# A change to a kernel

A Trainium2 kernel in raw Bass. Each change is traced through the code before it is run; then its result is given, and at the end why.

## The inputs

From the reference program:

~~~python
kernel_name = 'mk_cond_resid_d2_seqx_r8_1a7272'
~~~

The reference program's inputs, by name, type and shape:

~~~text
x: float32 [32, 32, 256]
cond_2048: float32 [32, 256]
L1_cond_ada_w: float32 [256, 1536]
L1_cond_ada_b: float32 [1536]
L1_cond_qkv_w: float32 [256, 6144]
L1_cond_qkv_b: float32 [6144]
L1_cond_out_w: float32 [2048, 256]
L1_cond_out_b: float32 [256]
L1_cond_ffn_w1: float32 [256, 1024]
L1_cond_ffn_b1: float32 [1024]
L1_cond_ffn_w2: float32 [1024, 256]
L1_cond_ffn_b2: float32 [256]
~~~

## The kernel

This version passes the check below.

~~~python
from contextlib import ExitStack
import concourse.bass as bass
from concourse import mybir
F32 = mybir.dt.float32
F32R = mybir.dt.float32r
ALU = mybir.AluOpType
ACT = mybir.ActivationFunctionType
AX_X = mybir.AxisListType.X
P = 128
HALVES = 2
EPS = 1e-6
def cond_resid_block_kernel(nc, x, cond, ada_w, ada_b, qkv_w, qkv_b, out_w, out_b,
                            ffn_w1, ffn_b1, ffn_w2, ffn_b2, out):
    B, T, C = x.shape
    TOK = B * T
    CT = C // P
    INNER = out_w.shape[0]
    NH = INNER // P
    GH = 4
    NG = NH // GH
    HT = TOK // HALVES
    HB = B // HALVES
    TG = HT // P
    QB = P // T
    MLP = ffn_w1.shape[1]
    MT = MLP // P
    ADA = ada_w.shape[1] // P
    SCALE = float(P) ** -0.5
    PIECE = 512
    UNIT_BANKS = 2 * GH + TG
    assert T == 32 and HT == PIECE and GH * P == PIECE and CT == 2 and MT == 8
    B_QKV, B_ADA = 0, 3 * NH
    B_OUT = B_ADA + ADA
    B_F1 = B_OUT + CT
    B_F2 = B_F1 + MT
    NBIAS = B_F2 + CT
    SHIFT1, SCALE1, GATE1, SHIFT2, SCALE2, GATE2 = range(6)
    ADA1 = 2 * CT
    PE_LAGS = [[0] + list(range(6, 17)), [0] + list(range(3, 18)), [0] + list(range(8, 16))]
    DVE_LAGS = [[j for j in range(1, T) if j not in lags] for lags in PE_LAGS]
    DIAG_LAGS = PE_LAGS[0] + sorted(set(PE_LAGS[1] + PE_LAGS[2]) - set(PE_LAGS[0]))
    ND = len(DIAG_LAGS) * CT
    DVE_STEPS = [sum(CT * (len(d) + 1) for d in DVE_LAGS[:n]) for n in range(4)]
    CHUNKS = [(0, HT // 2), (HT // 2, HT // 2), (HT, HT)]
    NC = len(CHUNKS)
    NORMS = CHUNKS + [(0, HT), (HT, HT)]
    with ExitStack() as ctx:
        def sb(name, shape, dt=F32):
            return ctx.enter_context(nc.sbuf_tensor(name, shape, dt))
        def sem(name):
            return ctx.enter_context(nc.semaphore(name))
        x0 = sb("x0", [P, CT, TOK])
        xc = sb("xc", [P, CT, TOK])
        x1h = sb("x1h", [P, CT, TOK], F32R)
        x1l = sb("x1l", [P, CT, TOK], F32R)
        yacc = sb("yacc", [P, CT, TOK])
        raw = sb("raw", [P, 8 * PIECE])
        wh = sb("wh", [P, 8 * PIECE], F32R)
        wl = sb("wl", [P, 8 * PIECE], F32R)
        pool = sb("pool", [P, 16 * PIECE])
        pt = sb("pt", [P, HALVES, TG, GH, P])
        oh = sb("oh", [P, GH, HT], F32R)
        ol = sb("ol", [P, GH, HT], F32R)
        sd = sb("sd", [P, PIECE])
        pe_ = sb("pexp", [P, PIECE])
        pn = sb("pnorm", [P, PIECE])
        ident = sb("ident", [P, P])
        ones = sb("ones", [P, P])
        rows = sb("rows", [NBIAS, P])
        crow = sb("crow", [B, C])
        bT = sb("bT", [P, NBIAS])
        condT = sb("condT", [P, CT, B])
        adaT = sb("adaT", [P, ADA, B])
        bg = sb("bg", [P, 3, GH])
        mx = sb("mx", [P, GH * TG])
        sm = sb("sm", [P, GH * TG])
        rc = sb("rc", [P, GH * TG])
        ve = sb("ve", [P, TG])
        rs = sb("rs", [P, TG])
        mhalf = sb("mhalf", [P, TG])
        with nc.sbuf_tensor("diag", [P, ND, P], F32) as diag, \
                nc.sbuf_tensor("adaw", [P, CT, ada_w.shape[1]], F32) as adaw:
            pass
        hh = sb("hh", [P, MT, HT], F32R)
        hl = sb("hl", [P, MT, HT], F32R)
        q_sb = pool[:, 0:2048].rearrange("p (h t) -> p h t", h=GH)
        k_sb = pool[:, 2048:4096].rearrange("p (h t) -> p h t", h=GH)
        v_sb = pool[:, 4096:8192].rearrange("p (s g n) -> p s g n", s=HALVES, g=TG)
        xtok = pool[:, 6144:8192].rearrange("p (n c) -> p n c", c=C)
        hf = q_sb
        sq2 = k_sb
        otok = v_sb
        banks = [ctx.enter_context(nc.psum_tensor(f"bank{i}", [P, 512], F32)) for i in range(8)]
        PB, S_BANK, OB, YB = banks[0:3], banks[3], banks[4:6], banks[6:8]
        s_x = [sem(f"x_chunk{n}_loaded") for n in range(NC)]
        s_row = [sem("cond_loaded"), sem("biases_loaded")]
        s_adaw = [sem("adaw_first_loaded"), sem("adaw_rest_loaded")]
        s_raw = [sem(f"raw_{n}_loaded") for n in ("q", "k", "v", "o")]
        s_const, s_id0, s_zero = sem("constants_set"), sem("ident_zeroed"), sem("pt_zeroed")
        s_condt, s_cond = sem("cond_transposed"), sem("cond_copied")
        s_bt, s_btc = sem("biases_transposed"), sem("biases_copied")
        s_bgfree, s_bg = sem("group_biases_free"), sem("group_biases_copied")
        s_xt = sem("x_transposed")
        s_xe = [sem(f"x_chunk{n}_copied") for n in range(NC)]
        s_diag = [sem("diagonals_by_scalar"), sem("diagonals_by_gpsimd")]
        s_cpe, s_cdve = sem("conv_pe_done"), sem("conv_dve_steps")
        s_adap, s_adat = sem("ada_product"), sem("ada_steps")
        s_in, s_mean, s_xm, s_sq = sem("ln_input"), sem("ln_mean"), sem("ln_centred"), sem("ln_squares")
        s_var, s_ve, s_rs, s_rb = sem("ln_var"), sem("ln_var_eps"), sem("ln_rstd"), sem("ln_rstd_spread")
        s_sc, s_mod, s_x1f = sem("ln_scaled"), sem("ln_normed"), sem("x1_full")
        s_hi, s_lo = sem("x1_high"), sem("x1_low")
        s_whi, s_wlo = sem("weights_high"), sem("weights_low")
        s_proj, s_ev = sem("projections"), sem("projections_copied")
        s_s, s_mx, s_sd, s_e = sem("scores"), sem("score_max"), sem("scores_less_max"), sem("exps")
        s_sum, s_rc, s_pn, s_pt = sem("exp_sums"), sem("sum_recips"), sem("probs"), sem("probs_transposed")
        s_pv, s_ohi, s_olo = sem("attn_out"), sem("attn_out_high"), sem("attn_out_low")
        s_y, s_ya = sem("out_proj"), sem("out_proj_added")
        s_res, s_xs, s_gt = sem("residual_gated"), sem("residuals_summed"), sem("ffn_gated")
        s_f1, s_hf, s_hhi = sem("ffn_hidden"), sem("gelu_done"), sem("hidden_high")
        s_hlo = (sem("hidden_low_even"), sem("hidden_low_odd"))
        s_f2, s_fin, s_ft = sem("ffn_out"), sem("result_ready"), sem("result_transposed")
        s_fe = (sem("result_copied_v"), sem("result_copied_a"))
        s_out = sem("stored")
        def part(t, ct, span):
            return t[:, ct, span[0]:span[0] + span[1]]
        def half(t, ct, n):
            return part(t, ct, (n * HT, HT))
        def by_batch(ap):
            return ap.rearrange("p (b t) -> p b t", t=T)
        def ada(chunk, ct, span):
            b0, nb = span[0] // T, span[1] // T
            return adaT[:, CT * chunk + ct, b0:b0 + nb].unsqueeze(2).to_broadcast([P, nb, T])
        def ln_in(n, ct):
            return part(xc if n < NC else yacc, ct, NORMS[n])
        def ln_c(n, ct):
            return part(yacc if n < NC else x0, ct, NORMS[n])
        def ln_sq(n, ct):
            if n < NC:
                return part(x0, ct, NORMS[n])
            return half(x0, ct, 1) if n == NC else sq2[:, ct, :]
        CONV_BANKS = [PB[0:2], YB, YB]
        STAT_BANK = [S_BANK, S_BANK, S_BANK, YB[0], OB[0]]
        RSTD_BANK = [S_BANK, S_BANK, S_BANK, S_BANK, OB[0]]
        ADA_PARTS = [(0, ADA1), (ADA1, 2 * ADA1), (2 * ADA1, ADA)]
        ADA_BANKS = [PB[2], YB[0], YB[1]]
        ADA_STEPS = [1, 3, 4]
        ALL, FRONT, BACK = slice(0, HT), slice(0, HT // 2), slice(HT // 2, HT)
        FFN2_PIECES = [(0, 0, YB[0][:, ALL], ALL), (0, 1, YB[1][:, ALL], ALL), (1, 0, YB[0][:, ALL], ALL),
                       (1, 1, YB[1][:, FRONT], FRONT), (1, 1, PB[0][:, FRONT], BACK)]
        x_v = x.rearrange("(n q) t c -> (q t) n c", q=QB)
        out_v = out.rearrange("(n q) t c -> (q t) n c", q=QB)
        qkv_v = qkv_w.rearrange("(k p) n -> p k n", p=P)
        block = ctx.enter_context(nc.Block())
        @block.sync
        def _(sp):
            def load_x(n):
                t0, nt = CHUNKS[n][0] // P, CHUNKS[n][1] // P
                sp.dma_start(xtok[:, t0:t0 + nt, :], x_v[:, t0:t0 + nt, :]).then_inc(s_x[n], 16)
            def load_adaw(i, c0, c1):
                sp.dma_start(adaw[:, :, c0:c1], ada_w.rearrange("(k p) n -> p k n", p=P)[:, :, c0:c1])\
                    .then_inc(s_adaw[i], 16)
            def load_group(hg):
                for i in range(3):
                    if not isinstance(hg, int):
                        sp.wait_ge(s_wlo, hg * 8 - 8 + 2 * i + 2)
                    sp.dma_start(raw[:, 1024 * i:1024 * (i + 1)].rearrange("p (k n) -> p k n", k=CT),
                                 qkv_v[:, :, bass.ds(hg * PIECE + i * INNER, PIECE)]).then_inc(s_raw[i], 16)
                if not isinstance(hg, int):
                    sp.wait_ge(s_wlo, hg * 8)
                sp.dma_start(raw[:, 3072:4096].rearrange("p (h n) -> p h n", h=GH),
                             out_w[bass.ds(hg * PIECE, PIECE), :].rearrange("(h p) n -> p h n", p=P))\
                    .then_inc(s_raw[3], 16)
            load_x(0)
            load_x(1)
            load_adaw(0, 0, ADA1 * P)
            load_x(2)
            for at, src in ((B_QKV, qkv_b), (B_ADA, ada_b), (B_OUT, out_b), (B_F1, ffn_b1), (B_F2, ffn_b2)):
                n = src.shape[0] // P
                sp.dma_start(rows[at:at + n, :], src.rearrange("(n p) -> n p", p=P)).then_inc(s_row[1], 16)
            load_group(0)
            load_adaw(1, ADA1 * P, ADA * P)
            with sp.Fori(1, NG) as hg:
                load_group(hg)
            w1_v = ffn_w1.rearrange("(k p) n -> p k n", p=P)
            w2_v = ffn_w2.rearrange("(k p) n -> p k n", p=P)
            for i in range(4):
                sp.wait_ge(s_wlo, 8 * (NG - 1) + 2 * i + 2)
                dst = raw[:, 1024 * i:1024 * (i + 1)]
                if i < 2:
                    sp.dma_start(dst, w1_v[:, i, :]).then_inc(s_raw[i], 16)
                else:
                    sp.dma_start(dst.rearrange("p (k n) -> p k n", k=4), w2_v[:, 4 * (i - 2):4 * (i - 1), :])\
                        .then_inc(s_raw[i], 16)
            for n in range(2 * HALVES):
                sp.wait_ge(s_fe[n % 2], n // 2 + 1)
                sp.dma_start(out_v[:, 2 * n:2 * n + 2, :],
                             otok[:, 0, n, :].rearrange("p (m c) -> p m c", c=C)).then_inc(s_out, 16)
            sp.wait_ge(s_out, 16 * 2 * HALVES)
        @block.gpsimd
        def _(g):
            g.memset(ident[:, :], 0.0).then_inc(s_id0, 1)
            g.wait_ge(s_id0, 1)
            g.affine_select(out=ident[:, :], in_=ident[:, :], compare_op=ALU.not_equal, fill=1.0,
                            base=0, pattern=[[-1, P]], channel_multiplier=1).then_inc(s_const, 1)
            g.memset(ones[:, :], 1.0 / C).then_inc(s_const, 1)
            g.memset(mhalf[:, :], -0.5).then_inc(s_const, 1)
            g.wait_ge(s_const, 3)
            g.wait_ge(s_cond, 1)
            for n in range(1, ND, 2):
                j, ct = DIAG_LAGS[n // CT], n % CT
                g.tensor_scalar(diag[:, n, :], ident[:, :], condT[:, ct, T - 1 - j:T - j], 0.0,
                                ALU.mult, ALU.add).then_inc(s_diag[1], 1)
            def low_parts(hg, pieces):
                for p in pieces:
                    cols = slice(PIECE * p, PIECE * (p + 1))
                    g.wait_ge(s_whi, hg * 8 + (p + 1))
                    g.tensor_tensor(wl[:, cols], raw[:, cols], wh[:, cols].bitcast(F32), ALU.subtract)\
                        .then_inc(s_wlo, 1)
            def rstd(n):
                nt = NORMS[n][1] // P
                g.wait_ge(s_ve, n + 1)
                g.tensor_tensor(rs[:, 0:nt], ve[:, 0:nt], mhalf[:, 0:nt], ALU.pow).then_inc(s_rs, 1)
            low_parts(0, range(0, 2))
            rstd(0)
            low_parts(0, range(2, 6))
            g.memset(pt[:, :, :, :, :], 0.0).then_inc(s_zero, 1)
            rstd(1)
            low_parts(0, range(6, 8))
            rstd(2)
            low_parts(1, range(0, 6))
            with g.Fori(1, NG - 1) as hg:
                low_parts(hg, range(6, 8))
                low_parts(hg + 1, range(0, 6))
            low_parts(NG - 1, range(6, 8))
            low_parts(NG, range(0, 4))
            rstd(3)
            low_parts(NG, range(4, 8))
            def hidden_low(n, m):
                g.wait_ge(s_hhi, MT * n + m + 1)
                g.tensor_tensor(hl[:, m, :], hf[:, m % 4, :], hh[:, m, :].bitcast(F32), ALU.subtract)\
                    .then_inc(s_hlo[0], 1)
            for m in (0, 2, 4):
                hidden_low(0, m)
            rstd(4)
            hidden_low(0, 6)
            for m in (0, 2, 4, 6):
                hidden_low(1, m)
        @block.scalar
        def _(a):
            a.dma_start(crow[:, :], cond).then_inc(s_row[0], 16)
            def high_parts(hg, pieces):
                first = isinstance(hg, int) and hg == 0
                for p in pieces:
                    cols = slice(PIECE * p, PIECE * (p + 1))
                    if p % 2 == 0:
                        a.wait_ge(s_raw[p // 2], hg * 16 + 16)
                        if not first:
                            if p < 6:
                                a.wait_ge(s_proj, hg * 24 - 8 + 4 * (p // 2))
                            else:
                                a.wait_ge(s_y, hg * 4)
                    a.activation(wh[:, cols], raw[:, cols], ACT.Copy).then_inc(s_whi, 1)
            a.wait_ge(s_const, 1)
            a.wait_ge(s_cond, 1)
            for n in range(0, ND, 2):
                j, ct = DIAG_LAGS[n // CT], n % CT
                a.activation(diag[:, n, :], ident[:, :], ACT.Copy,
                             scale=condT[:, ct, T - 1 - j:T - j]).then_inc(s_diag[0], 1)
                if n == 6:
                    a.wait_ge(s_xt, 2)
                    for c in range(CT):
                        a.activation(part(x0, c, CHUNKS[1]), OB[1][:, 256 * c:256 * (c + 1)], ACT.Copy)\
                            .then_inc(s_xe[1], 1)
            for ct in range(CT):
                a.wait_ge(s_xt, 3 + ct)
                a.activation(part(x0, ct, CHUNKS[2]), YB[ct][:, :], ACT.Copy).then_inc(s_xe[2], 1)
            def group_biases(hg, first, count):
                if not (isinstance(hg, int) and hg == 0):
                    if first == 0:
                        a.wait_ge(s_ev, hg * 24)
                    else:
                        a.wait_ge(s_ohi, hg * 8)
                    a.sem_inc(s_bgfree, 1)
                if isinstance(hg, int) and hg == 0:
                    a.wait_ge(s_btc, 1)
                src = bT[:, B_QKV:B_QKV + 3 * NH].rearrange("p (w g h) -> p w g h", w=3, g=NG)
                a.activation(bg[:, first:first + count, :], src[:, first:first + count, bass.ds(hg, 1), :]
                             .rearrange("p w g h -> p w (g h)"), ACT.Copy).then_inc(s_bg, 1)
            def squares(n):
                for ct in range(CT):
                    a.wait_ge(s_xm, CT * n + ct + 1)
                    a.activation(ln_sq(n, ct), ln_c(n, ct), ACT.Square).then_inc(s_sq, 1)
            def x1_high(n):
                for ct in range(CT):
                    a.wait_ge(s_x1f, CT * n + ct + 1)
                    a.activation(part(x1h, ct, NORMS[n]), ln_c(n, ct), ACT.Copy).then_inc(s_hi, 1)
            a.wait_ge(s_bt, 1)
            a.activation(bT[:, :], PB[2][:, 0:NBIAS], ACT.Copy).then_inc(s_btc, 1)
            high_parts(0, range(0, 2))
            squares(0)
            high_parts(0, range(2, 4))
            group_biases(0, 0, 3)
            high_parts(0, range(4, 5))
            x1_high(0)
            high_parts(0, range(5, 6))
            def evac(hg, u, j):
                a.wait_ge(s_proj, hg * 24 + (12 * u + j + 1))
                src = PB[j % 3][:, :]
                if j < 2 * GH:
                    dst = (q_sb if j < GH else k_sb)[:, j % GH, :]
                    a.activation(dst, src, ACT.Identity, bias=bg[:, j // GH, j % GH:j % GH + 1])\
                        .then_inc(s_ev, 1)
                else:
                    a.activation(v_sb[:, u, j - 2 * GH, :], src, ACT.Copy).then_inc(s_ev, 1)
            def evac_chunk(j):
                chunk, i = divmod(j, 6)
                t0, nt = CHUNKS[chunk]
                a.wait_ge(s_proj, j + 1)
                if i < 4:
                    for h in range(2):
                        head = 2 * (i % 2) + h
                        m = a.activation((q_sb if i < 2 else k_sb)[:, head, t0:t0 + nt],
                                         PB[j % 3][:, nt * h:nt * (h + 1)], ACT.Identity,
                                         bias=bg[:, i // 2, head:head + 1])
                    m.then_inc(s_ev, 1)
                else:
                    a.activation(v_sb[:, 0, t0 // P + i - 4, :], PB[j % 3][:, :], ACT.Copy).then_inc(s_ev, 1)
            def exps(hg, u):
                a.wait_ge(s_sd, hg * 2 + (u + 1))
                a.activation(pe_[:, :], sd[:, :], ACT.Exp, scale=SCALE).then_inc(s_e, 1)
            def o_high(hg, prev, heads):
                for h in heads:
                    a.wait_ge(s_pv, hg * 8 + (4 * prev + h + 1))
                    a.activation(oh[:, h, :], OB[h % 2][:, :], ACT.Identity,
                                 bias=bg[:, 2, h:h + 1]).then_inc(s_ohi, 1)
            def second_half(hg, last=False):
                for j in (5, 6, 7, 8):
                    evac(hg, 1, j)
                    if j == 5:
                        high_parts(hg + 1, range(0, 2))
                high_parts(hg + 1, range(2, 4))
                exps(hg, 1)
                evac(hg, 1, 9)
                evac(hg, 1, 10)
                if last:
                    squares(3)
                evac(hg, 1, 11)
                high_parts(hg + 1, range(4, 6))
            def group(hg, last=False):
                group_biases(hg, 0, 2)
                a.wait_ge(s_bg, hg * 2)
                for j in range(4):
                    evac(hg, 0, j)
                o_high(hg, -1, (0, 1))
                evac(hg, 0, 4)
                o_high(hg, -1, (2, 3))
                group_biases(hg, 2, 1)
                for j in (5, 6, 7, 8, 9):
                    evac(hg, 0, j)
                    if j == 7:
                        high_parts(hg, range(6, 8))
                exps(hg, 0)
                evac(hg, 0, 10)
                evac(hg, 0, 11)
                a.wait_ge(s_bg, hg * 2 + 1)
                for j in range(4):
                    evac(hg, 1, j)
                o_high(hg, 0, (0, 1))
                evac(hg, 1, 4)
                o_high(hg, 0, (2, 3))
                second_half(hg, last)
            a.wait_ge(s_bg, 1)
            for j in range(UNIT_BANKS):
                if j == UNIT_BANKS - 1:
                    exps(0, 0)
                evac_chunk(j)
                if j == 0:
                    squares(1)
                if j == 4:
                    x1_high(1)
            high_parts(0, range(6, 8))
            squares(2)
            o_high(0, 0, range(GH))
            x1_high(2)
            for j in range(5):
                evac(0, 1, j)
            second_half(0)
            with a.Fori(1, NG - 1) as hg:
                group(hg)
            group(NG - 1, last=True)
            o_high(NG, -1, (0, 1, 2))
            x1_high(3)
            o_high(NG, -1, (3,))
            high_parts(NG, range(6, 8))
            def hidden(n, m):
                a.wait_ge(s_f1, MT * n + m + 1)
                if MT * n + m >= 4:
                    a.wait_ge(s_hlo[m % 2], (MT * n + m - 4) // 2 + 1)
                a.activation(hf[:, m % 4, :], PB[m % 3][:, :], ACT.Gelu,
                             bias=bT[:, B_F1 + m:B_F1 + m + 1]).then_inc(s_hf, 1)
                a.wait_ge(s_hf, MT * n + m + 1)
                a.activation(hh[:, m, :], hf[:, m % 4, :], ACT.Copy).then_inc(s_hhi, 1)
            for m in range(MT):
                hidden(0, m)
                if m == 3:
                    squares(4)
            x1_high(4)
            for m in range(MT):
                hidden(1, m)
            for n in range(HALVES):
                a.wait_ge(s_ft, 2 * n + 2)
                a.activation(otok[:, 0, 2 * n + 1, :], OB[1][:, :], ACT.Copy).then_inc(s_fe[1], 1)
        @block.vector
        def _(v):
            v.wait_ge(s_condt, 1)
            v.tensor_copy(condT[:, :, :], S_BANK[:, 0:CT * B].rearrange("p (k b) -> p k b", k=CT))\
                .then_inc(s_cond, 1)
            v.wait_ge(s_xt, 1)
            for ct in range(CT):
                v.tensor_copy(part(x0, ct, CHUNKS[0]), OB[0][:, 256 * ct:256 * (ct + 1)]).then_inc(s_xe[0], 1)
            def conv(n, i0, i1):
                for i in range(i0, i1):
                    j = DVE_LAGS[n][i]
                    for ct in range(CT):
                        xs = by_batch(part(x0, ct, CHUNKS[n]))
                        acc = by_batch(part(xc, ct, CHUNKS[n]))
                        w = condT[:, ct, T - 1 - j:T - j]
                        if i == 0:
                            v.scalar_tensor_tensor(out=acc[:, :, j:], in0=xs[:, :, :T - j], scalar=w,
                                                   in1=xs[:, :, j:], op0=ALU.mult, op1=ALU.add).then_inc(s_cdve, 1)
                            v.tensor_copy(acc[:, :, 0:j], xs[:, :, 0:j]).then_inc(s_cdve, 1)
                        else:
                            v.wait_ge(s_cdve, DVE_STEPS[n] + (2 * (ct + 1) if i == 1 else CT * i + ct + 1))
                            v.scalar_tensor_tensor(out=acc[:, :, j:], in0=xs[:, :, :T - j], scalar=w,
                                                   in1=acc[:, :, j:], op0=ALU.mult, op1=ALU.add).then_inc(s_cdve, 1)
            def conv_sum(n):
                nt = CHUNKS[n][1]
                v.wait_ge(s_cdve, DVE_STEPS[n + 1])
                for ct in range(CT):
                    v.wait_ge(s_cpe, CT * n + ct + 1)
                    acc = part(xc, ct, CHUNKS[n])
                    v.tensor_tensor(acc, acc, CONV_BANKS[n][ct][:, 0:nt], ALU.add).then_inc(s_in, 1)
            def centre(n):
                v.wait_ge(s_mean, n + 1)
                v.wait_ge(s_in, CT * (n + 1))
                for ct in range(CT):
                    v.tensor_tensor(ln_c(n, ct), ln_in(n, ct), STAT_BANK[n][:, 0:NORMS[n][1]], ALU.subtract)\
                        .then_inc(s_xm, 1)
            def scale_up(n):
                for ct in range(CT):
                    v.wait_ge(s_sq, CT * n + ct + 1)
                    c = by_batch(ln_c(n, ct))
                    v.tensor_tensor(c, c, ada(SCALE1 if n < NC else SCALE2, ct, NORMS[n]), ALU.mult)\
                        .then_inc(s_sc, 1)
            def var_eps(n):
                nt = NORMS[n][1] // P
                v.wait_ge(s_var, n + 1)
                v.tensor_scalar(ve[:, 0:nt], STAT_BANK[n][:, 0:nt], EPS, None, ALU.add).then_inc(s_ve, 1)
            def norm(n):
                v.wait_ge(s_rb, n + 1)
                v.wait_ge(s_sc, CT * (n + 1))
                for ct in range(CT):
                    v.tensor_tensor(ln_c(n, ct), ln_c(n, ct), RSTD_BANK[n][:, 0:NORMS[n][1]], ALU.mult)\
                        .then_inc(s_mod, 1)
            def shift(n):
                for ct in range(CT):
                    v.wait_ge(s_mod, CT * n + ct + 1)
                    c = by_batch(ln_c(n, ct))
                    v.tensor_tensor(c, c, ada(SHIFT1 if n < NC else SHIFT2, ct, NORMS[n]), ALU.add)\
                        .then_inc(s_x1f, 1)
            def x1_low(n):
                for ct in range(CT):
                    v.wait_ge(s_hi, CT * n + ct + 1)
                    v.tensor_tensor(part(x1l, ct, NORMS[n]), ln_c(n, ct),
                                    part(x1h, ct, NORMS[n]).bitcast(F32), ALU.subtract).then_inc(s_lo, 1)
            def modulation(i):
                (m0, m1), n = ADA_PARTS[i], ADA_PARTS[i][1] - ADA_PARTS[i][0]
                v.wait_ge(s_adap, i + 1)
                v.tensor_tensor(adaT[:, m0:m1, :], ADA_BANKS[i][:, 0:n * B].rearrange("p (m b) -> p m b", b=B),
                                bT[:, B_ADA + m0:B_ADA + m1].unsqueeze(2).to_broadcast([P, n, B]),
                                ALU.add).then_inc(s_adat, 1)
            def one_plus(i, scale):
                v.wait_ge(s_adat, ADA_STEPS[i])
                sc = adaT[:, CT * scale:CT * (scale + 1), :]
                v.tensor_scalar(sc, sc, 1.0, None, ALU.add).then_inc(s_adat, 1)
                v.wait_ge(s_adat, ADA_STEPS[i] + 1)
            def softmax_front(hg, u):
                scores = S_BANK[:, :].rearrange("p (n k) -> p n k", k=T)
                v.wait_ge(s_s, hg * 2 + (u + 1))
                v.tensor_reduce(mx[:, :], scores, AX_X, ALU.max).then_inc(s_mx, 1)
                v.wait_ge(s_mx, hg * 2 + (u + 1))
                v.tensor_tensor(sd[:, :].rearrange("p (n k) -> p n k", k=T), scores,
                                mx[:, :].unsqueeze(2).to_broadcast([P, GH * TG, T]), ALU.subtract)\
                    .then_inc(s_sd, 1)
            def softmax_probs(hg, u):
                e3 = pe_[:, :].rearrange("p (n k) -> p n k", k=T)
                v.wait_ge(s_e, hg * 2 + (u + 1))
                v.tensor_reduce(sm[:, :], e3, AX_X, ALU.add).then_inc(s_sum, 1)
                v.wait_ge(s_sum, hg * 2 + (u + 1))
                v.reciprocal(rc[:, :], sm[:, :]).then_inc(s_rc, 1)
                v.wait_ge(s_rc, hg * 2 + (u + 1))
                v.tensor_tensor(pn[:, :].rearrange("p (n k) -> p n k", k=T), e3,
                                rc[:, :].unsqueeze(2).to_broadcast([P, GH * TG, T]), ALU.mult)\
                    .then_inc(s_pn, 1)
            def softmax_transpose(hg, u):
                v.wait_ge(s_pn, hg * 2 + (u + 1))
                for b in range(QB):
                    rows_b = slice(T * b, T * (b + 1))
                    dst = pt[rows_b, u, :, :, T * b:T * (b + 1)].rearrange("p g h q -> p (g h) q")
                    v.transpose(dst, pn[rows_b, :].rearrange("p (n k) -> p n k", k=T)).then_inc(s_pt, 1)
            def softmax_back(hg, u):
                softmax_probs(hg, u)
                softmax_transpose(hg, u)
            def o_low(hg, prev, heads):
                group = hg if prev >= 0 else hg - 1
                for h in heads:
                    v.wait_ge(s_ohi, hg * 8 + (4 * prev + h + 1))
                    v.scalar_tensor_tensor(out=ol[:, h, :], in0=OB[h % 2][:, :],
                                           scalar=bT[:, bass.ds(group * GH + (2 * NH + h), 1)],
                                           in1=oh[:, h, :].bitcast(F32), op0=ALU.add, op1=ALU.subtract)\
                        .then_inc(s_olo, 1)
            def add_y(hg, prev, first=False):
                hn = prev % 2
                for ct in range(CT):
                    v.wait_ge(s_y, hg * 4 + (2 * prev + ct + 1))
                    if first:
                        v.tensor_copy(half(yacc, ct, hn), YB[ct][:, :]).then_inc(s_ya, 1)
                    else:
                        v.wait_ge(s_ya, hg * 4 + (2 * prev + ct - 3))
                        v.tensor_tensor(half(yacc, ct, hn), half(yacc, ct, hn), YB[ct][:, :], ALU.add)\
                            .then_inc(s_ya, 1)
            def unit(hg, u, first_y=False):
                o_low(hg, u - 1, range(GH))
                add_y(hg, u - 1, first_y)
                softmax_front(hg, u)
                softmax_back(hg, u)
            v.wait_ge(s_cond, 1)
            v.wait_ge(s_xe[0], CT)
            conv(0, 0, len(DVE_LAGS[0]))
            conv_sum(0)
            centre(0)
            v.wait_ge(s_btc, 1)
            modulation(0)
            one_plus(0, SCALE1)
            v.wait_ge(s_xe[1], CT)
            conv(1, 0, 1)
            var_eps(0)
            scale_up(0)
            conv(1, 1, 3)
            norm(0)
            shift(0)
            conv(1, 3, 5)
            x1_low(0)
            conv(1, 5, len(DVE_LAGS[1]))
            conv_sum(1)
            v.wait_ge(s_xe[2], CT)
            conv(2, 0, 1)
            centre(1)
            conv(2, 1, 2)
            scale_up(1)
            var_eps(1)
            conv(2, 2, 4)
            norm(1)
            shift(1)
            conv(2, 4, 5)
            x1_low(1)
            conv(2, 5, len(DVE_LAGS[2]))
            softmax_front(0, 0)
            softmax_probs(0, 0)
            v.wait_ge(s_zero, 1)
            softmax_transpose(0, 0)
            conv_sum(2)
            centre(2)
            o_low(0, 0, (0, 1))
            scale_up(2)
            var_eps(2)
            o_low(0, 0, (2,))
            norm(2)
            shift(2)
            o_low(0, 0, (3,))
            x1_low(2)
            add_y(0, 0, first=True)
            modulation(1)
            modulation(2)
            one_plus(2, SCALE2)
            softmax_front(0, 1)
            softmax_back(0, 1)
            unit(1, 0, first_y=True)
            unit(1, 1)
            with v.Fori(2, NG - 1) as hg:
                unit(hg, 0)
                unit(hg, 1)
            unit(NG - 1, 0)
            def residual(n):
                span = NORMS[NC + n]
                for ct in range(CT):
                    v.wait_ge(s_ya, 2 * (2 * (NG - 1) + n) + ct + 1)
                    y = by_batch(half(yacc, ct, n))
                    v.scalar_tensor_tensor(out=y, in0=y, scalar=bT[:, B_OUT + ct:B_OUT + ct + 1],
                                           in1=ada(GATE1, ct, span), op0=ALU.add, op1=ALU.mult).then_inc(s_res, 1)
                for ct in range(CT):
                    v.wait_ge(s_res, CT * n + ct + 1)
                    v.tensor_tensor(half(yacc, ct, n), half(yacc, ct, n), half(xc, ct, n), ALU.add)\
                        .then_inc(s_in, 1)
            def residual_sum(n):
                for ct in range(CT):
                    v.wait_ge(s_in, CT * (NC + n) + ct + 1)
                    v.tensor_tensor(half(xc, ct, n), half(xc, ct, n), half(yacc, ct, n), ALU.add)\
                        .then_inc(s_xs, 1)
            o_low(NG - 1, 0, range(GH))
            add_y(NG - 1, 0)
            residual(0)
            softmax_front(NG - 1, 1)
            softmax_probs(NG - 1, 1)
            centre(3)
            softmax_transpose(NG - 1, 1)
            var_eps(3)
            scale_up(3)
            o_low(NG, -1, (0, 1))
            norm(3)
            o_low(NG, -1, (2,))
            shift(3)
            o_low(NG, -1, (3,))
            x1_low(3)
            add_y(NG, -1)
            residual(1)
            def hidden_low(n, m):
                v.wait_ge(s_hhi, MT * n + m + 1)
                v.tensor_tensor(hl[:, m, :], hf[:, m % 4, :], hh[:, m, :].bitcast(F32), ALU.subtract)\
                    .then_inc(s_hlo[1], 1)
            hidden_low(0, 1)
            centre(4)
            hidden_low(0, 3)
            scale_up(4)
            var_eps(4)
            residual_sum(0)
            hidden_low(0, 5)
            norm(4)
            shift(4)
            hidden_low(0, 7)
            x1_low(4)
            residual_sum(1)
            def gated(piece):
                n, ct, bank, toks = FFN2_PIECES[piece]
                span = (n * HT + toks.start, toks.stop - toks.start)
                dst = part(x0, ct, span)
                v.wait_ge(s_f2, piece + 1)
                v.scalar_tensor_tensor(out=by_batch(dst), in0=by_batch(bank),
                                       scalar=bT[:, B_F2 + ct:B_F2 + ct + 1],
                                       in1=ada(GATE2, ct, span), op0=ALU.add, op1=ALU.mult)\
                    .then_inc(s_gt, 1)
                v.wait_ge(s_gt, piece + 1)
                v.wait_ge(s_xs, CT * n + ct + 1)
                v.tensor_tensor(dst, dst, part(xc, ct, span), ALU.add).then_inc(s_fin, 1)
            def store_copy(n):
                v.wait_ge(s_ft, 2 * n + 1)
                v.tensor_copy(otok[:, 0, 2 * n, :], S_BANK[:, :]).then_inc(s_fe[0], 1)
            gated(0)
            gated(1)
            for m in (1, 3, 5, 7):
                hidden_low(1, m)
            store_copy(0)
            gated(2)
            gated(3)
            gated(4)
            store_copy(1)
        @block.tensor
        def _(pe):
            pe.wait_ge(s_const, 1)
            pe.wait_ge(s_row[0], 16)
            for ct in range(CT):
                m = pe.transpose(S_BANK[:, B * ct:B * (ct + 1)], crow[:, ct * P:(ct + 1) * P], ident[0:B, 0:B])
            m.then_inc(s_condt, 1)
            for n in range(2):
                t0, nt = CHUNKS[n][0] // P, CHUNKS[n][1] // P
                pe.wait_ge(s_x[n], 16)
                for ct in range(CT):
                    for t in range(nt):
                        c0 = ct * nt * P + t * P
                        m = pe.transpose(OB[n][:, c0:c0 + P], xtok[:, t0 + t, ct * P:(ct + 1) * P], ident[:, :])
                m.then_inc(s_xt, 1)
            def conv(n, i0, i1):
                nt, last = CHUNKS[n][1], len(PE_LAGS[n]) - 1
                for i in range(i0, i1):
                    j = PE_LAGS[n][i]
                    for ct in range(CT):
                        d = DIAG_LAGS.index(j)
                        pe.wait_ge(s_diag[ct], d + 1)
                        xs = by_batch(part(x0, ct, CHUNKS[n]))
                        dst = by_batch(CONV_BANKS[n][ct][:, 0:nt])
                        m = pe.matmul(dst[:, :, j:], diag[:, CT * d + ct, :], xs[:, :, :T - j],
                                      start=(i == 0), stop=(i == last))
                        if i == last:
                            m.then_inc(s_cpe, 1)
            def mean(n):
                pe.wait_ge(s_const, 2)
                pe.wait_ge(s_in, CT * (n + 1))
                for ct in range(CT):
                    m = pe.matmul(STAT_BANK[n][:, 0:NORMS[n][1]], ones[:, :], ln_in(n, ct),
                                  start=(ct == 0), stop=(ct == CT - 1))
                m.then_inc(s_mean, 1)
            def var(n):
                pe.wait_ge(s_sq, CT * (n + 1))
                for t in range(NORMS[n][1] // P):
                    for ct in range(CT):
                        m = pe.matmul(STAT_BANK[n][:, t:t + 1], ln_sq(n, ct)[:, t * P:(t + 1) * P], ones[:, 0:1],
                                      start=(ct == 0), stop=(ct == CT - 1))
                m.then_inc(s_var, 1)
            def spread(n):
                pe.wait_ge(s_rs, n + 1)
                for t in range(NORMS[n][1] // P):
                    m = pe.matmul(RSTD_BANK[n][:, t * P:(t + 1) * P], rs[:, t:t + 1].to_broadcast([P, P]),
                                  ident[:, :], start=True, stop=True)
                m.then_inc(s_rb, 1)
            def modulation(i):
                m0, m1 = ADA_PARTS[i]
                for c in range(m0, m1):
                    for kt in range(CT):
                        m = pe.matmul(ADA_BANKS[i][:, (c - m0) * B:(c - m0 + 1) * B],
                                      adaw[:, kt, c * P:(c + 1) * P], condT[:, kt, :],
                                      start=(kt == 0), stop=(kt == CT - 1))
                m.then_inc(s_adap, 1)
            pe.wait_ge(s_xe[0], CT)
            conv(0, 0, 4)
            pe.wait_ge(s_x[2], 16)
            for ct in range(CT):
                for t in range(TG):
                    m = pe.transpose(YB[ct][:, t * P:(t + 1) * P], xtok[:, TG + t, ct * P:(ct + 1) * P], ident[:, :])
                m.then_inc(s_xt, 1)
            conv(0, 4, 8)
            pe.wait_ge(s_row[1], 16 * 5)
            pe.transpose(PB[2][:, 0:NBIAS], rows[:, :], ident[0:NBIAS, 0:NBIAS]).then_inc(s_bt, 1)
            conv(0, 8, len(PE_LAGS[0]))
            pe.wait_ge(s_adaw[0], 16)
            pe.wait_ge(s_btc, 1)
            modulation(0)
            mean(0)
            pe.wait_ge(s_xe[1], CT)
            pe.wait_ge(s_xe[2], CT)
            conv(1, 0, 1)
            var(0)
            conv(1, 1, 4)
            spread(0)
            conv(1, 4, len(PE_LAGS[1]))
            def three(dst, w_cols, act, start, stop):
                a_hi, a_lo = act
                pe.matmul(dst, wl[:, w_cols], a_hi, start=start, stop=False)
                pe.matmul(dst, wh[:, w_cols], a_lo, start=False, stop=False)
                return pe.matmul(dst, wh[:, w_cols], a_hi, start=False, stop=stop)
            def v_tile(dst, t0):
                tk = slice(t0, t0 + P)
                for kt in range(CT):
                    wc = slice(2048 + PIECE * kt, 2048 + PIECE * (kt + 1))
                    pe.matmul(dst, x1l[:, kt, tk], wh[:, wc], start=(kt == 0), stop=False)
                    pe.matmul(dst, x1h[:, kt, tk], wl[:, wc], start=False, stop=False)
                    m = pe.matmul(dst, x1h[:, kt, tk], wh[:, wc], start=False, stop=(kt == CT - 1))
                return m
            def project(hg, u, js):
                toks = slice(u * HT, (u + 1) * HT)
                for j in js:
                    if j % GH == 0:
                        pe.wait_ge(s_wlo, hg * 8 + (2 * (j // GH) + 2))
                    pe.wait_ge(s_ev, hg * 24 + (12 * u + j - 2))
                    dst = PB[j % 3][:, :]
                    if j < 2 * GH:
                        for kt in range(CT):
                            c0 = 1024 * (j // GH) + PIECE * kt + P * (j % GH)
                            m = three(dst, slice(c0, c0 + P), (x1h[:, kt, toks], x1l[:, kt, toks]),
                                      kt == 0, kt == CT - 1)
                    else:
                        m = v_tile(dst, u * HT + P * (j - 2 * GH))
                    m.then_inc(s_proj, 1)
            def project_chunk(chunk, banks_of):
                t0, nt = CHUNKS[chunk]
                toks = slice(t0, t0 + nt)
                for i in banks_of:
                    j = 6 * chunk + i
                    if i % 2 == 0:
                        pe.wait_ge(s_wlo, i + 2)
                    if j >= 3:
                        pe.wait_ge(s_ev, j - 2)
                    if i < 4:
                        for h in range(2):
                            for kt in range(CT):
                                c0 = 1024 * (i // 2) + PIECE * kt + P * (2 * (i % 2) + h)
                                m = three(PB[j % 3][:, nt * h:nt * (h + 1)], slice(c0, c0 + P),
                                          (x1h[:, kt, toks], x1l[:, kt, toks]), kt == 0, kt == CT - 1)
                    else:
                        m = v_tile(PB[j % 3][:, :], t0 + P * (i - 4))
                    m.then_inc(s_proj, 1)
            def scores(hg, u):
                pe.wait_ge(s_ev, hg * 24 + (12 * u + (2 * GH if not (isinstance(hg, int) and hg + u == 0) else 10)))
                if not (isinstance(hg, int) and hg + u == 0):
                    pe.wait_ge(s_sd, hg * 2 + u)
                for h in range(GH):
                    for t in range(TG):
                        for b in range(QB):
                            c = t * P + b * T
                            m = pe.matmul(S_BANK[b * T:(b + 1) * T, (t * GH + h) * T:(t * GH + h + 1) * T],
                                          q_sb[:, h, c:c + T], k_sb[:, h, c:c + T], start=True, stop=True)
                m.then_inc(s_s, 1)
            def attend(hg, prev, h, first=False):
                hn = prev % 2
                if h == 0:
                    pe.wait_ge(s_pt, hg * 8 + (4 * prev + 4))
                    pe.wait_ge(s_ev, hg * 24 + (12 * prev + 12))
                if not (first and h < 2):
                    pe.wait_ge(s_olo, hg * 8 + (4 * prev + h - 1))
                for t in range(TG):
                    m = pe.matmul(OB[h % 2][:, t * P:(t + 1) * P], v_sb[:, hn, t, h * P:(h + 1) * P],
                                  pt[:, hn, t, h, :], start=True, stop=True)
                m.then_inc(s_pv, 1)
            def out_proj(hg, prev, h, first=False):
                pe.wait_ge(s_olo, hg * 8 + (4 * prev + h + 1))
                if h == 0:
                    pe.wait_ge(s_wlo, (hg if prev >= 0 else hg - 1) * 8 + 8)
                    if not first:
                        pe.wait_ge(s_ya, hg * 4 + 2 * prev)
                for ct in range(CT):
                    c0 = 3072 + C * h + P * ct
                    m = three(YB[ct][:, :], slice(c0, c0 + P), (oh[:, h, :], ol[:, h, :]), h == 0, h == GH - 1)
                    if h == GH - 1:
                        m.then_inc(s_y, 1)
            def unit(hg, u, last=False):
                project(hg, u, range(0, 4))
                attend(hg, u - 1, 0)
                attend(hg, u - 1, 1)
                project(hg, u, (4,))
                attend(hg, u - 1, 2)
                out_proj(hg, u - 1, 0)
                attend(hg, u - 1, 3)
                for h in (1, 2, 3):
                    out_proj(hg, u - 1, h)
                project(hg, u, (5, 6, 7, 8))
                scores(hg, u)
                project(hg, u, (9,))
                if last:
                    mean(3)
                project(hg, u, (10, 11))
                if last:
                    var(3)
            pe.wait_ge(s_lo, CT)
            pe.wait_ge(s_adat, 2)
            project_chunk(0, (0,))
            mean(1)
            project_chunk(0, (1, 2))
            var(1)
            project_chunk(0, (3,))
            spread(1)
            project_chunk(0, (4, 5))
            conv(2, 0, 4)
            pe.wait_ge(s_lo, CT * 2)
            project_chunk(1, range(0, 5))
            scores(0, 0)
            project_chunk(1, (5,))
            conv(2, 4, len(PE_LAGS[2]))
            pe.wait_ge(s_sd, 1)
            mean(2)
            attend(0, 0, 0, True)
            attend(0, 0, 1, True)
            var(2)
            attend(0, 0, 2, True)
            out_proj(0, 0, 0, True)
            spread(2)
            attend(0, 0, 3, True)
            for h in (1, 2, 3):
                out_proj(0, 0, h, True)
            pe.wait_ge(s_lo, CT * 3)
            project(0, 1, range(0, 4))
            pe.wait_ge(s_adaw[1], 16)
            pe.wait_ge(s_ya, 2)
            modulation(1)
            project(0, 1, range(4, 8))
            modulation(2)
            project(0, 1, (8,))
            scores(0, 1)
            project(0, 1, (9, 10, 11))
            pe.wait_ge(s_adat, ADA_STEPS[2])
            with pe.Fori(1, NG - 1) as hg:
                unit(hg, 0)
                unit(hg, 1)
            unit(NG - 1, 0)
            unit(NG - 1, 1, last=True)
            attend(NG, -1, 0)
            attend(NG, -1, 1)
            pe.wait_ge(s_sd, 2 * NG)
            spread(3)
            attend(NG, -1, 2)
            out_proj(NG, -1, 0)
            attend(NG, -1, 3)
            for h in (1, 2, 3):
                out_proj(NG, -1, h)
            def ffn1(n, tiles):
                if 0 in tiles:
                    pe.wait_ge(s_lo, CT * (NC + n + 1))
                    pe.wait_ge(s_wlo, 8 * NG + 4)
                toks = slice(n * HT, (n + 1) * HT)
                for i in tiles:
                    if i >= 3 or n:
                        pe.wait_ge(s_hf, MT * n + max(i - 2, 0))
                    for kt in range(CT):
                        c0 = MLP * kt + P * i
                        m = three(PB[i % 3][:, :], slice(c0, c0 + P), (x1h[:, kt, toks], x1l[:, kt, toks]),
                                  kt == 0, kt == CT - 1)
                    m.then_inc(s_f1, 1)
            def ffn2(piece, k):
                n, ct, bank, toks = FFN2_PIECES[piece]
                pe.wait_ge(s_hlo[k % 2], (MT * n + k) // 2 + 1)
                c0 = 2048 + C * k + P * ct
                m = three(bank, slice(c0, c0 + P), (hh[:, k, toks], hl[:, k, toks]), k == 0, k == MT - 1)
                if k == MT - 1:
                    m.then_inc(s_f2, 1)
            def result_transposes(n, pair):
                pe.wait_ge(s_fin, CT * (n + 1) + n * pair)
                bank = (S_BANK, OB[1])[pair]
                if n:
                    pe.wait_ge(s_fe[pair], n)
                for i in range(2):
                    for ct in range(CT):
                        t = 2 * pair + i
                        m = pe.transpose(bank[:, C * i + P * ct:C * i + P * (ct + 1)],
                                         half(x0, ct, n)[:, t * P:(t + 1) * P], ident[:, :])
                m.then_inc(s_ft, 1)
            ffn1(0, range(0, 4))
            mean(4)
            ffn1(0, range(4, 6))
            var(4)
            ffn1(0, range(6, 8))
            spread(4)
            pe.wait_ge(s_wlo, 8 * NG + 8)
            pe.wait_ge(s_ya, 4 * NG)
            for k in range(MT):
                ffn2(0, k)
                ffn2(1, k)
            ffn1(1, range(MT))
            result_transposes(0, 0)
            result_transposes(0, 1)
            for piece in (2, 3):
                for k in range(MT):
                    ffn2(piece, k)
            for k in range(MT):
                ffn2(4, k)
                if k == MT - 3:
                    result_transposes(1, 0)
            result_transposes(1, 1)
_INS = ['x', 'cond_2048', 'L1_cond_ada_w', 'L1_cond_ada_b', 'L1_cond_qkv_w', 'L1_cond_qkv_b', 'L1_cond_out_w',
        'L1_cond_out_b', 'L1_cond_ffn_w1', 'L1_cond_ffn_b1', 'L1_cond_ffn_w2', 'L1_cond_ffn_b2']
_OUTS = [((32, 32, 256), 'float32')]
def kernel(**inputs):
    import numpy as _np
    import concourse.bacc as _bacc
    from concourse import mybir as _mybir
    from concourse.bass_utils import run_bass_kernel_spmd as _run
    nc = _bacc.Bacc("TRN2", target_bir_lowering=False, num_devices=1)
    arrays, args = {}, []
    for name in _INS:
        a = _np.ascontiguousarray(inputs[name])
        arrays[f"in_{name}_dram"] = a
        args.append(nc.dram_tensor(f"in_{name}_dram", a.shape, _mybir.dt.from_np(a.dtype), kind="ExternalInput").ap())
    for i, (shape, dtype) in enumerate(_OUTS):
        dt = _mybir.dt.from_np(_np.dtype(dtype))
        args.append(nc.dram_tensor(f"out_{i}_dram", shape, dt, kind="ExternalOutput").ap())
    cond_resid_block_kernel(nc, *args)
    r = _run(nc, [arrays], core_ids=[0])
    got = tuple(r.results[0][f"out_{i}_dram"] for i in range(len(_OUTS)))
    return got[0]
~~~

## The check

Each version is built for the chip and then run in the instruction-level simulator with its race detector on. The run must end, and the outputs must be finite and agree with the reference within bounds. A version can fail by a data race, a semaphore race, a deadlock, NaN or inf, wrong values, a read of memory that it has not written, or a refusal by the build. The simulator fills memory that was never written with NaN and refuses most reads of bytes that still belong to an earlier tile.

## Change 1, to the kernel above

~~~diff
--- before.py
+++ after.py
@@ -75,9 +75,10 @@
         mx = sb("mx", [P, GH * TG])
         sm = sb("sm", [P, GH * TG])
         rc = sb("rc", [P, GH * TG])
-        ve = sb("ve", [P, TG])
-        rs = sb("rs", [P, TG])
-        mhalf = sb("mhalf", [P, TG])
+        ve = sb("ve", [P, P])
+        rs = sb("rs", [P, P])
+        mhalf = sb("mhalf", [P, P])
+        pick = sb("pick", [P, TG, P])
         with nc.sbuf_tensor("diag", [P, ND, P], F32) as diag, \
                 nc.sbuf_tensor("adaw", [P, CT, ada_w.shape[1]], F32) as adaw:
             pass
@@ -204,7 +205,11 @@
                             base=0, pattern=[[-1, P]], channel_multiplier=1).then_inc(s_const, 1)
             g.memset(ones[:, :], 1.0 / C).then_inc(s_const, 1)
             g.memset(mhalf[:, :], -0.5).then_inc(s_const, 1)
-            g.wait_ge(s_const, 3)
+            g.memset(pick[:, :, :], 0.0).then_inc(s_const, 1)
+            g.wait_ge(s_const, 4)
+            for t in range(TG):
+                g.memset(pick[T * t:T * t + 1, t, :], 1.0).then_inc(s_const, 1)
+            g.wait_ge(s_const, 4 + TG)
             g.wait_ge(s_cond, 1)
             for n in range(1, ND, 2):
                 j, ct = DIAG_LAGS[n // CT], n % CT
@@ -219,7 +224,7 @@
             def rstd(n):
                 nt = NORMS[n][1] // P
                 g.wait_ge(s_ve, n + 1)
-                g.tensor_tensor(rs[:, 0:nt], ve[:, 0:nt], mhalf[:, 0:nt], ALU.pow).then_inc(s_rs, 1)
+                g.tensor_tensor(rs[0:T * nt, :], ve[0:T * nt, :], mhalf[0:T * nt, :], ALU.pow).then_inc(s_rs, 1)
             low_parts(0, range(0, 2))
             rstd(0)
             low_parts(0, range(2, 6))
@@ -455,7 +460,7 @@
             def var_eps(n):
                 nt = NORMS[n][1] // P
                 v.wait_ge(s_var, n + 1)
-                v.tensor_scalar(ve[:, 0:nt], STAT_BANK[n][:, 0:nt], EPS, None, ALU.add).then_inc(s_ve, 1)
+                v.tensor_scalar(ve[0:T * nt, :], STAT_BANK[n][0:T * nt, 0:P], EPS, None, ALU.add).then_inc(s_ve, 1)
             def norm(n):
                 v.wait_ge(s_rb, n + 1)
                 v.wait_ge(s_sc, CT * (n + 1))
@@ -701,16 +706,19 @@
                 m.then_inc(s_mean, 1)
             def var(n):
                 pe.wait_ge(s_sq, CT * (n + 1))
-                for t in range(NORMS[n][1] // P):
-                    for ct in range(CT):
-                        m = pe.matmul(STAT_BANK[n][:, t:t + 1], ln_sq(n, ct)[:, t * P:(t + 1) * P], ones[:, 0:1],
-                                      start=(ct == 0), stop=(ct == CT - 1))
+                for ct in range(CT):
+                    for t in range(NORMS[n][1] // P):
+                        m = pe.matmul(STAT_BANK[n][T * t:T * (t + 1), 0:P], ones[:, 0:T],
+                                      ln_sq(n, ct)[:, t * P:(t + 1) * P], start=(ct == 0), stop=(ct == CT - 1))
                 m.then_inc(s_var, 1)
             def spread(n):
+                nt = NORMS[n][1] // P
+                if n == 0:
+                    pe.wait_ge(s_const, 4 + TG)
                 pe.wait_ge(s_rs, n + 1)
-                for t in range(NORMS[n][1] // P):
-                    m = pe.matmul(RSTD_BANK[n][:, t * P:(t + 1) * P], rs[:, t:t + 1].to_broadcast([P, P]),
-                                  ident[:, :], start=True, stop=True)
+                for t in range(nt):
+                    m = pe.matmul(RSTD_BANK[n][:, t * P:(t + 1) * P], pick[0:T * nt, t, :], rs[0:T * nt, :],
+                                  start=True, stop=True)
                 m.then_inc(s_rb, 1)
             def modulation(i):
                 m0, m1 = ADA_PARTS[i]
~~~

### Trace

1. The diff, in order.
 - Allocations: `ve`, `rs`, `mhalf` grow from [P, 4] to [P, P]; new `pick` is [P, 4, P].
 - GpSimd setup: `pick` zeroed (s_const 4), four one-partition memsets to 1.0 (s_const 5 to 8), then a wait for 8.
 - `rstd`: operates on partitions 0 to 32·nt, 128 columns.
 - `var_eps`: reads `STAT_BANK[n][0:T * nt, 0:P]`.
 - `var`: ct outside, t inside; output on quadrant t, columns 0 to 127; stationary `ones[:, 0:T]`.
 - `spread`: stationary `pick[0:T * nt, t, :]`, moving `rs[0:T * nt, :]`, plus a wait on s_const at n = 0.

2. Does SBUF still fit? With TOK = 1024, five [P,2,1024] tensors take 40960 bytes, raw/wh/wl 49152, pool 32768, pt 16384, oh/ol 16384, sd/pexp/pnorm 6144, ident/ones 1024, rows 512, crow 1024. `rows` has NBIAS partitions, so NBIAS is at most 128 and bT at most 512; condT 256, adaT 1536, bg and mx/sm/rc about 240. That is about 166900. The new ve/rs/mhalf/pick take 1536 + 2048 = 3584, and hh/hl 32768, which gives about 203250. The Trainium skill's SBUF page puts the usable space near 208 KiB, 212992 bytes, so about 9.7 KB remains.

3. Does the overlay move apart? `diag` has 16 lags times 2, 32·512 = 16384 bytes, the size of `hh`; `adaw` is 12288 bytes and lies under `hl`. All start after the new tensors and shift together, so the alias pairs are unaltered.

4. Is `pick` written correctly? `g.memset(pick[:, :, :], 0.0)` brings s_const to 4. `g.wait_ge(s_const, 4)` separates it from the overlapping ones memsets. Trip t = 0 writes partition 0, slot 0; t = 1 partition 32, slot 1; t = 3 partition 96, slot 3. These are disjoint, with legal quadrant starts. `g.wait_ge(s_const, 4 + TG)` then requires 8, the exact total 1+1+1+1+4.

5. Can old waits on s_const be met by the wrong increment? TensorE and ScalarE wait for 1 (ident), TensorE for 2 (ones). The sole incrementing engine is GpSimd, and the new increments come after values 1 to 3 and after the same first three instructions. The wait for 4 holds back later increments. The GpSimd read of `ident` for the diagonals is now behind 8, a stronger wait than 3, and `mhalf` is covered by it too. No instruction before those memsets waits on anything but s_id0 and s_const, so no cycle arises.

6. `var(0)`: nt = 2. ct = 0: t = 0 writes S_BANK[0:32, 0:128] with start; t = 1 writes S_BANK[32:64, 0:128] with start. ct = 1 then adds to each. Could the start of t = 1 clear the bits of t = 0 while its group is open? The skill's PSUM page says a first matmul clears the 2 KiB bank only on the 32-partition quadrants written, and groups in different quadrants are independent. M = 32 at 32t fills exactly one quadrant, so ct = 1 accumulates properly in each. For n = 2, 3, 4, nt = 4 uses all four quadrants, one group each.

7. Operand legality there: `ones[:, 0:T]` is K = 128, M = 32; moving is 128 fp32 columns. Output start partitions 0/32/64/96 are the column tiles, as the TensorE page asks. All four use the full row range, so no two row tiles write one bank. The value is the sum of squares times 1/C for each token, copied over 32 rows, tokens along the columns.

8. Does the wider output of `var` overwrite a mean still being read? It writes columns 0 to 127 instead of 0 to 3, over what `mean` left. `pe.wait_ge(s_sq, CT * (n + 1))` needs both squares, each of which waits for `s_xm`, incremented by `centre` after its read of that bank. Both reads are finished.

9. `var_eps` reads exactly the partitions written: 64 for n = 0, 1 and 128 otherwise, columns 0 to 127. VectorE has one PSUM input, legal. It waits for `s_var` at n + 1, raised by the last matmul; matmuls complete in program order. No unwritten partitions of `ve` reach GpSimd, since `rstd` uses the same `T * nt`. All `mhalf` columns are set.

10. Could `ve` or `rs` be overwritten early? `var(n+1)` follows `spread(n)` on TensorE, and `spread(n)` waits for `s_rs` at n + 1; hence s_var n + 2 implies `rstd(n)` finished reading `ve`. `rstd(n+1)` waits s_ve n + 2, after s_var, after the earlier `spread` matmuls completed. For example, spread(1) precedes var(2), and spread(3) precedes var(4). Both reuses are ordered.

11. `spread(0)`: K = 64, M = 128, N = 128. Output of t = 0 is Σ pick[k,0,m]·rs[k,tok], only k = 0 nonzero, giving rs[0, tok]; t = 1 gives rs[32, tok]. For nt = 4, t = 3 picks row 96. Other rows hold finite values times 0, as each covered row was written in this trip. Operands both start at partition 0 with equal K. Columns t·P to (t+1)·P match the tokens used by `norm`. Each group is one matmul with start and stop, so later clears do not matter.

12. Does `spread` see `pick` initialised? At n = 0 it has `pe.wait_ge(s_const, 4 + TG)`; later calls follow on the same engine.

13. Does `spread` overwrite the variance before `var_eps` reads it? Same bank for n = 0, 1, 2, 4; the chain s_ve, s_rs, `spread` orders them. For n = 3 the variance sits in YB[0]; `out_proj(NG, -1, 0)` is the next writer and comes behind `spread(3)` in TensorE order, which needs s_rs = 4. S_BANK is free after `pe.wait_ge(s_sd, 2 * NG)`. For n = 4, OB[0] was last read by `o_low`, before the s_in that `mean(4)` needs.

14. Numerically, the result is the same reciprocal root as before in another layout, with fp32 products by 1 and 0; positive base from EPS, so pow is finite.

15. Forecast: no fault is found. The riskiest new access is the interleaved accumulation over quadrants in `var`; the output slice `STAT_BANK[n][T * t:T * (t + 1), 0:P]` closes it by giving each group its own quadrant. A pass is expected, the remaining doubt being whether some checker treats those open groups bank-wide.

Verdict before the run: it passes the check (chance of passing: 90 in 100).

### Result

The version passed the check.

## Why change 1 passed

A near version failed with a data race:

~~~text
RaceCondition: Serialization hazard (Pool instruction with Q7 core 0 writing SBUF partitions 32-47 then Pool instruction with Q7 core 2 writing SBUF partitions 32-47): the earlier instruction is Pool instruction #12 and engine Pool is only synchronized with Pool instructions through #10 when the current instruction issues; two Q7 cores both reading, or both writing, the same 16 SBUF partitions at the same time can corrupt data and hang the Pool engine (seen on trn2 hardware). Make the Pool engine wait for the earlier instruction's completion before it issues the current one.
Earlier instruction:
[cut]
~~~

From that version to this one:

~~~diff
--- before.py
+++ after.py
@@ -210,4 +210,5 @@
             for t in range(TG):
                 g.memset(pick[T * t:T * t + 1, t, :], 1.0).then_inc(s_const, 1)
+            g.wait_ge(s_const, 4 + TG)
             g.wait_ge(s_cond, 1)
             for n in range(1, ND, 2):
~~~

The easiest place to break is GpSimd's own instruction stream after the one-partition memsets. `g.memset(pick[T * t:T * t + 1, t, :], 1.0)` starts at partition 0, 32, 64 or 96, and the Q7 cores are counted from that start, so core 0 does each of these writes. The diagonals that follow, `g.tensor_scalar(diag[:, n, :], ...)`, start at partition 0, where partitions 32-47 belong to core 2.

Without a wait between them, core 2 can write partitions 32-47 while core 0 still writes there. The near version lacks exactly `g.wait_ge(s_const, 4 + TG)` on GpSimd, and its message names core 0 writing 32-47, then core 2 writing 32-47. The earlier instruction must be the t = 1 memset, the only GpSimd write in this kernel that starts at partition 32. The later one starts at partition 0, and the first such instruction after the memsets is the first diagonal; the cut text does not name it. The remaining `g.wait_ge(s_cond, 1)` concerns VectorE's copy and orders neither.

With the line, s_const must reach 8, so all four memsets are complete first. The zeroing memset is ordered by `g.wait_ge(s_const, 4)`. The rule comes from the message: two cores must not both read, or both write, the same 16 partitions at once. It speaks of partitions, and here the bytes in `pick` and `diag` differ.

On a chip. No chip run of this version is shown, and a pass in the simulator leaves that open.

The trace in hindsight. The forecast was right, but the trace missed the risk that this wait closes. Step 4 recounted it correctly (1+1+1+1+4 = 8) and step 5 saw that the diagonals are "now behind 8", yet both treated it as a matter of `ident`, `mhalf` and initialised `pick`, with no account of which Q7 core serves partition 32.

False: step 15, "The riskiest new access is the interleaved accumulation over quadrants in `var`"; the near version failed on the Pool memsets against the next Pool write. Step 4's "These are disjoint" is true of the bytes and does not cover the core hazard. The pass settles the doubt in step 15 about bank-wide open groups for this simulator. Step 2 rested on an estimate of NBIAS, bounded by 128.

To carry over. When a GpSimd instruction starts at a partition other than 0, count its Q7 cores from that start, and check that a completion wait separates it from neighbouring GpSimd instructions whose different cores both read or both write the same 16 partitions, even where the bytes are disjoint.
